# A change to a kernel

A Trainium2 kernel in raw Bass. Each change is traced through the code before it is run; then its result is given, and at the end why.

## The inputs

From the reference program:

~~~python
kernel_name = 'mk_seq_preln_d2_jaxref_r4_fa5cc8'
~~~

The reference program's inputs, by name, type and shape:

~~~text
L0_attn_hidden_states: float32 [16, 512, 256]
L0_attn_w_q: float32 [256, 256]
L0_attn_w_k: float32 [256, 256]
L0_attn_w_v: float32 [256, 256]
L0_attn_w_o: float32 [256, 256]
L0_ffn_fast_b: float32 [16, 16]
L0_ffn_w_fc: float32 [1024, 256]
L0_ffn_w_proj: float32 [256, 1024]
L0_ffn_u: float32 [1024, 16]
L0_ffn_v: float32 [16, 256]
L0_ffn_gate: float32 []
L1_attn_qkv_w: float32 [768, 256]
L1_attn_qkv_b: float32 [768]
L1_attn_out_w: float32 [256, 256]
L1_attn_out_b: float32 [256]
L1_ffn_W_in: float32 [2040, 256]
L1_ffn_b_in: float32 [2040]
L1_ffn_W_out: float32 [256, 2040]
~~~

## The kernel

This version passes the check below. Parts that the changes do not touch are left out, as marked.

~~~python
import concourse.bass as bass
from concourse import mybir
from contextlib import ExitStack
import numpy as np
F32 = mybir.dt.float32
F16 = mybir.dt.float16
ACT = mybir.ActivationFunctionType
ALU = mybir.AluOpType
AX = mybir.AxisListType
P = 128
B, S, D = 16, 512, 256
T = S // P
KD = D // P
H = 16
HD = D // H
HH = P // HD
G = 4
NG = H // G
QSCALE = HD ** -0.5
BLK = 256
F0 = 1024
M0 = F0 // P
PAR, DEPTH = 8, 7
NODES = 2 ** (DEPTH + 1) - 1
INNER = 2 ** DEPTH - 1
LEAVES = NODES - INNER
EPS = 1e-5
RANK = 16
HI, LO = 0, 1
QPART = [HI, HI, LO]
KPART = [HI, LO, HI]
SLOTS = len(QPART)
WS = 64.0
MROW = 96
NMR = 3 * (S // BLK)
KROWS = MROW + NMR
PAIR = 2
PAIRS = B // PAIR
PHASES = 8
ATT = {0: 0, 1: 1, 4: 2, 5: 3}
NATT = len(ATT)
UPD = 6
UNITS = PAIR * M0
TREES = PAIR * PAR
LEAD = {0: 5, 1: 6, 4: 5, 5: 6}
AHEAD = 15
NORM_AT = {11: 0, 12: 1, 13: 2, 15: 3}
LAST_MAX = H - 1 - LEAD[0]
T_AT, QK0_AT, V_AT, QK1_AT = LAST_MAX + 1, LAST_MAX + 2, LAST_MAX + 3, H - 1
def build(nc, t, out):
    ctx = ExitStack()
    with ctx:
        def sb(name, shape, dt=F32):
            return ctx.enter_context(nc.sbuf_tensor(name, shape, dt))
        def sem(name):
            return ctx.enter_context(nc.semaphore(name))
        x = [sb(f"x{q}", [P, T, D]) for q in range(PAIR)]
        h = sb("h", [P, T, D])
        hT = [sb(f"hT{i}", [P, 2, KD, S], F16) for i in range(PAIR)]
        wq = [sb(f"wq{l}", [P, 2, KD, D], F16) for l in range(2)]
        wk = [sb(f"wk{l}", [P, 2, KD, D], F16) for l in range(2)]
        wv = [sb(f"wv{l}", [P, 2, KD, D], F16) for l in range(2)]
        wo = [sb(f"wo{l}", [P, 2, KD, D], F16) for l in range(2)]
        wfc = sb("wfc", [P, 2, KD, F0], F16)
        wpr = sb("wpr", [P, M0, D])
        win = sb("win", [P, 2, KD, PAR, NODES], F16)
        wout = sb("wout", [P, 2, PAR, 2, D], F16)
        bqk = sb("bqk", [P, 4])
        bv = sb("bv", [P, 1, D])
        bo = sb("bo", [P, D])
        bin_ = sb("bin_", [P, PAR, 2])
        binw = sb("binw", [P, PAR, 2])
        anc = sb("anc", [INNER, NODES], F16)
        thr = sb("thr", [P, 2])
# ... lines 75 to 81 left out
        vn = sb("vn", [P, 2, T, H, 2 * HD])
# ... lines 83 to 88 left out
        rden = sb("rden", [P, T, H])
        stats = sb("stats", [P, T, 6])
        mean = sb("mean", [P, T])
        dif = sb("dif", [P, T])
        vpe = sb("vpe", [P, T])
        rstd = sb("rstd", [P, T])
        mhalf = sb("mhalf", [P, T])
        zero = sb("zero", [P, T, 2, 2])
        pr = probs[:].rearrange("p a b c s -> p (a b c) s")
        r2 = pr[:, 0:M0, :]
        rr = pr[:, M0:M0 + 4, :]
        actv = pr[:, 0:4, :].rearrange("p (a b) s -> p a b s", a=2)
        masked = pr[:, 4:8, :].rearrange("p (a b) s -> p a b s", a=2)
        mhi = pr[:, 8:10, :].bitcast(F16).rearrange("p a (b s) -> p a b s", b=2)
        mlo = pr[:, 10:12, :].bitcast(F16).rearrange("p a (b s) -> p a b s", b=2)
        dec = pr[:, 12:13, :].bitcast(F16).rearrange("p o (a s) -> p (o a) s", a=2)
        def flat(lo, hi):
            return pr[:, lo:hi, :].rearrange("p a s -> p (a s)")
        wabs, tgt, tlt, scl, hlf, nhl = flat(0, 4), flat(4, 8), flat(8, 12), flat(12, 14), flat(14, 16), flat(16, 18)
        fbs, uTs, vs, g1 = flat(18, 19)[0:RANK, 0:RANK], flat(19, 21)[0:RANK], flat(21, 22)[0:RANK, 0:D], flat(22, 24)[0:RANK]
        raw_attn = flat(24, 32).rearrange("p (w k n) -> p w k n", w=8, k=KD)
        raw_fc = oT[:].rearrange("p a s -> p (a s)").rearrange("p (k n) -> p k n", k=KD)
        raw_in = qst[:].rearrange("p a s -> p (a s)").bitcast(F32)[:, 0:KD * PAR * NODES].rearrange("p (k n) -> p k n", k=KD)
        raw_out = kst[:].rearrange("p a s -> p (a s)").bitcast(F32).rearrange("p (a l e) -> p a l e", a=PAR, l=2)
        onesf, onesp = h[:, 0, 0:P], h[:, 1, 0:P]
        ps = ctx.enter_context(nc.psum_tensor("ps", [P, 8, S], F32))
        bank = [ps[:, i, :] for i in range(8)]
        w_in = sem("w_in")
        abs_done = sem("abs_done")
        mean_ps = sem("mean_ps")
        tern = sem("tern")
        g1_ps = sem("g1_ps")
        g1_sb = sem("g1_sb")
        low_ps = sem("low_ps")
        ones_set = sem("ones_set")
# ... lines 124 to 157 left out
        aT_ps = sem("aT_ps")
        aT_hi = sem("aT_hi")
        aT_lo = sem("aT_lo")
        proj_ps = sem("proj_ps")
        acc_ps = sem("acc_ps")
        x_upd = sem("x_upd")
        fc_ps = sem("fc_ps")
        relu_rd = sem("relu_rd")
        sq = sem("sq")
        lg_ps = sem("lg_ps")
        out_used = sem("out_used")
        lg_act = sem("lg_act")
        dec_sb = sem("dec_sb")
        sel_ps = sem("sel_ps")
        masked_sb = sem("masked_sb")
        mhi_sb = sem("mhi_sb")
        mlo_sb = sem("mlo_sb")
        y_sb = sem("y_sb")
        y_out = [sem(f"y_out{q}") for q in range(PAIR)]
        block = ctx.enter_context(nc.Block())
        loads = [
            (raw_fc, t["wfcT"].rearrange("(k p) n -> p k n", p=P)),
            (wpr[:], t["wprT"].rearrange("(k p) n -> p k n", p=P)),
            (fbs, t["fast_b"]), (uTs, t["uT"]), (vs, t["v"]), (gate[:], t["gate"]),
            (idf[:], t["idf"]), (idb[:], t["idb"].bitcast(F16)),
            *((raw_attn[:, i], w.rearrange("(k p) n -> p k n", p=P)) for i, w in enumerate(
                (t["wq0"], t["wk0"], t["wv0"], t["wo0"], t["wqkvT"][:, 0:D], t["wqkvT"][:, D:2 * D], t["wqkvT"][:, 2 * D:3 * D], t["wo1T"]))),
            (raw_in, t["winT"].rearrange("(k p) n -> p k n", p=P)),
            (raw_out[0:INNER, :, 0, :], t["woutT"].rearrange("(a n) e -> n a e", n=NODES)[0:INNER]),
            (raw_out[0:LEAVES, :, 1, :], t["woutT"].rearrange("(a n) e -> n a e", n=NODES)[INNER:NODES]),
            (bqk[:], t["bqk"]), (bv[:], t["bv"].rearrange("p (a n) -> p a n", a=1)),
            (bin_[:], t["bin"].rearrange("p (a n) -> p a n", n=2)),
            (anc[:], t["anc"].bitcast(F16)), (bo[:], t["bo"]), (thr[:], t["thr"]),
        ]
        ALL_IN = 16 * (len(loads) - PAIR)
        w_parts = [(raw_attn[:, 4 * l + i], w[l][:, HI], w[l][:, LO]) for l in range(2) for i, w in enumerate((wq, wk, wv, wo))]
        w_parts += [
            (raw_in, *(win[:, p].rearrange("p k a n -> p k (a n)") for p in (HI, LO))),
            (raw_out[0:INNER, :, 0, :], wout[0:INNER, HI, :, 0, :], wout[0:INNER, LO, :, 0, :]),
            (raw_out[0:LEAVES, :, 1, :], wout[0:LEAVES, HI, :, 1, :], wout[0:LEAVES, LO, :, 1, :]),
            (raw_fc, wfc[:, HI], wfc[:, LO]),
        ]
        TERN = 20
        def head_at(ph, i):
            return bank[(2 if ph in (0, PHASES - 1) else 0) + i]
        def max_at(ph, e, tt):
            if ph % 2 == 0 and e < LEAD[ph]:
                return bank[tt % 2]
            return bank[(0, 1, 7)[(e % 2 * (T + 1) + tt) % 3]]
        def mrow_at(ph, p):
            if p == H // 2 - 1:
                return bank[7].bitcast(F16)
            return bank[2 + p if ph % 2 == 0 and p < 2 else 1].bitcast(F16)
        HID = [m if m < 2 else 2 + m % 2 for m in range(UNITS)]
        def tree_summed(eng, b, a, leaf):
            if a % PAR == PAR - 1 and leaf == 1:
                eng.wait_ge(acc_ps, b * (4 * T) + (3 + a // PAR) * T)
            else:
                eng.wait_ge(out_used, b * (PAIR * (2 * PAR - 1)) + (2 * a + leaf + 1 - a // PAR))
        @block.sync
        def _(sp):
            for dst, src in loads[:-PAIR]:
                sp.dma_start(dst, src).then_inc(w_in, 16)
            for q in range(PAIR):
                sp.dma_start(*loads[len(loads) - PAIR + q]).then_inc(y_out[q], 16)
            sp.wait_ge(stack_zero, 4)
            sp.dma_start(kst[MROW:KROWS, :, :], t["krows"].bitcast(F16).rearrange("r (a s) -> r a s", a=H)).then_inc(krows_in, 16)
            def load(b, q, wrap):
                sp.wait_ge(y_out[q], b * 16 + 16)
                sp.dma_start(x[q][:], t["x"][bass.ds(wrap * PAIR + q, 1)].rearrange("o (t p) d -> p (o t) d", p=P)).then_inc(x_in[q], 16)
            def stack_up(m):
                for hf in range(2):
                    for part in (HI, LO):
                        for c, (dst, slots) in enumerate(((qst, QPART), (kst, KPART))):
                            sp.wait_ge((qk_hi, qk_lo)[part], m * 4 + (2 * hf + c + 1))
                            for s in range(SLOTS):
                                if slots[s] == part:
                                    sp.dma_start(dst[s * HD:(s + 1) * HD, hf * HH:(hf + 1) * HH, :],
                                                 parts[:, part, 2 * hf + c, :]).then_inc(stack[hf], 16)
            load(0, 0, 0)
            stack_up(0)
            load(0, 1, 0)
            with sp.Fori(0, PAIRS) as b:
                for n in range(NATT):
                    m = b * NATT + n
                    for p in range(H // 2):
                        sp.wait_ge(mrow_sb, m * (H // 2) + (p + 1))
                        sp.dma_start(qst[MROW:KROWS, 2 * p:2 * p + 2, :],
                                     nrow[:, p % 2, :]).then_inc(mstack[p % 2], 16)
                    if n == NATT - 1:
                        load(b + 1, 0, (b + 1) % PAIRS)
                    stack_up(m + 1)
                load(b + 1, 1, (b + 1) % PAIRS)
            for q in range(PAIR):
                sp.wait_ge(x_in[q], 16 * (PAIRS + 1))
                sp.wait_ge(stack[q], (16 * 2 * SLOTS) * (PAIRS * NATT + 1))
        @block.gpsimd
        def _(pool):
# ... lines 256 to 259 left out
            def rstd_of(b, ph):
                pool.wait_ge(ln_mv, (b * PHASES + ph) * 7 + 7)
                nc.gpsimd.tensor_tensor(rstd[:], vpe[:], mhalf[:], ALU.pow).then_inc(ln_rstd, 1)
            def qk_low(n, c):
                pool.wait_ge(qk_sb, n * 4 + (c + 1))
                nc.gpsimd.tensor_tensor(parts[:, LO, c, :], qk[:, c % 2, :], parts[:, HI, c, :], ALU.subtract).then_inc(qk_lo, 1)
            def split_maxima(b, ph, pairs=range(H // 2)):
                n, l = b * NATT + ATT[ph], ph // 4
                for p in pairs:
                    u = p % 2
                    pool.wait_ge(max_rd, n * (H * T) + (p + 1) * 2 * T)
                    if p >= 2:
                        pool.wait_ge(mrow_ps, n * (H // 2) + (p - 1))
                    a = nmax[:, u, :, :, :] if l == 0 else nmax[:, u, :, 0:1, :].to_broadcast([P, T, 2, 2])
                    q = npart[:, u, :, :, :, :]
                    k = n * (4 * (H // 2)) + 4 * p
                    nc.gpsimd.tensor_tensor(q[:, :, 0, :, :], a, zero[:], ALU.add).then_inc(msplit, 1)
                    pool.wait_ge(msplit, k + 1)
                    nc.gpsimd.tensor_tensor(nres[:, u], a, q[:, :, 0, :, :], ALU.subtract).then_inc(msplit, 1)
                    pool.wait_ge(msplit, k + 2)
                    nc.gpsimd.tensor_tensor(q[:, :, 1, :, :], nres[:, u], zero[:], ALU.add).then_inc(msplit, 1)
                    pool.wait_ge(msplit, k + 3)
                    nc.gpsimd.tensor_tensor(q[:, :, 2, :, :], nres[:, u], q[:, :, 1, :, :], ALU.subtract).then_inc(msplit, 1)
                    if p == 6:
                        rstd_of(b, ph + 1)
                    if l == 1 and p == 3:
                        pool.wait_ge(ln_h, b * (PHASES * T) + (ph + 1) * T)
                        nc.gpsimd.tensor_tensor(x[ph % 2][:], x[ph % 2][:], bo[:].rearrange("p (o d) -> p o d", o=1).to_broadcast([P, T, D]),
                                                ALU.add).then_inc(xb_done, 1)
# ... lines 289 to 292 left out
            for c in range(4):
                qk_low(0, c)
            split_maxima(0, 0, (0,))
            with pool.Fori(0, PAIRS) as b:
                split_maxima(b, 0, range(1, H // 2))
                split_maxima(b, 1)
                rstd_of(b, 3)
                for m in range(UNITS):
                    pool.wait_ge(relu_rd, b * UNITS + (m + 1))
                    nc.gpsimd.tensor_tensor(r2[:, m % M0, :], rr[:, m % 4, :], rr[:, m % 4, :], ALU.mult).then_inc(sq, 1)
                    if m == M0 + 3:
                        rstd_of(b, 4)
                    if m == M0 + 5:
                        qk_low(b * NATT + 2, 0)
                        qk_low(b * NATT + 2, 1)
                qk_low(b * NATT + 2, 2)
                qk_low(b * NATT + 2, 3)
                split_maxima(b, 4)
                split_maxima(b, 5)
                for a in range(TREES):
                    for leaf, rows in ((0, INNER), (1, LEAVES)):
                        pool.wait_ge(mhi_sb, b * (2 * TREES) + (2 * a + leaf + 1))
                        if a >= 2:
                            tree_summed(pool, b, a - 2, leaf)
                        nc.gpsimd.tensor_tensor(mlo[0:rows, a % 2, leaf, :], masked[0:rows, a % 2, leaf, :],
                                                mhi[0:rows, a % 2, leaf, :], ALU.subtract).then_inc(mlo_sb, 1)
                    if a == 2:
                        rstd_of(b, 7)
# ... lines 321 to 325 left out
                    if a == TREES - 1:
                        qk_low((b + 1) * NATT, 2)
                        qk_low((b + 1) * NATT, 3)
                split_maxima(b + 1, 0, (0,))
        @block.scalar
        def _(act):
            act.wait_ge(w_in, ALL_IN)
            nc.scalar.activation(wabs, raw_fc.rearrange("p k n -> p (k n)"), ACT.Abs).then_inc(abs_done, 1)
            act.wait_ge(mean_ps, 2)
            nc.scalar.activation(wabs, wpr[:].rearrange("p k n -> p (k n)"), ACT.Abs).then_inc(abs_done, 1)
            act.wait_ge(g1_ps, 2)
            nc.scalar.activation(g1, ps[0:RANK, 4:6, :].rearrange("p a s -> p (a s)"), ACT.Copy).then_inc(g1_sb, 1)
            for i, (raw, hi, lo) in enumerate(w_parts):
                if i == len(w_parts) - 1:
                    act.wait_ge(tern, TERN)
                nc.scalar.activation(hi, raw, ACT.Copy, scale=WS).then_inc(w_hi, 1)
            def hT_high(b, ph):
                for k in range(KD):
                    act.wait_ge(hT_ps, (b * PHASES + ph) * KD + (k + 1))
                    nc.scalar.activation(hT[ph % 2][:, HI, k, :], head_at(ph, k), ACT.Copy).then_inc(hT_hi, 1)
            def qk_read(b, ph, c):
                n, l = b * NATT + ATT[ph], ph // 4
                act.wait_ge(qk_ps, n * 4 + (c + 1))
                scale = (1.0 if c % 2 else QSCALE) / WS
                bias = bqk[:, c:c + 1] if l else 0.0
                nc.scalar.activation(parts[:, HI, c, :], head_at(ph, c % 2), ACT.Identity, scale=scale, bias=bias).then_inc(qk_hi, 1)
                if c >= 2:
                    act.wait_ge(qk_lo, n * 4 + (c - 1))
                nc.scalar.activation(qk[:, c % 2, :], head_at(ph, c % 2), ACT.Identity, scale=scale, bias=bias).then_inc(qk_sb, 1)
            def values(b, ph):
                n = b * NATT + ATT[ph]
                for j in range(2):
                    act.wait_ge(v_ps, n * 2 + (j + 1))
                    nc.scalar.activation(vn[:, ph % 2, 2 * j:2 * j + 2, :, 0:HD].rearrange("p t a d -> p (t a) d"),
                                         head_at(ph, j).rearrange("p (a d) -> p a d", d=HD), ACT.Copy, scale=1.0 / WS).then_inc(v_sb, 2)
            def mrow_read(b, ph, p):
                n = b * NATT + ATT[ph]
                act.wait_ge(mrow_ps, n * (H // 2) + (p + 1))
                if p >= 2:
                    act.wait_ge(mstack[p % 2], n * (4 * 16) + 16 * (p // 2))
                nc.scalar.activation(nrow[:, p % 2, :], mrow_at(ph, p)[0:2 * NMR, 0:S], ACT.Copy).then_inc(mrow_sb, 1)
            def attention(b, ph):
                n = b * NATT + ATT[ph]
                for s in range(H + G + 1):
                    p = (s + LEAD[ph] - 1) // 2 - 1
                    if (s + LEAD[ph]) % 2 == 1 and p < H // 2:
                        mrow_read(b, ph, p)
                    if s == T_AT + 1:
                        hT_high(b, ph + 1)
                    if ph + 1 in ATT:
                        for c in {QK0_AT + 1: (0, 1), QK1_AT + 1: (2, 3)}.get(s, ()):
                            qk_read(b, ph + 1, c)
                        if s == V_AT + 1 and ph == 0:
                            values(b, ph + 1)
                        if s == AHEAD + 3:
                            mrow_read(b, ph + 1, 0)
                    if s % G == 0 and s >= 2 * G:
                        g = s // G - 2
                        act.wait_ge(pv_step, n * (4 * NG) + 4 * (g + 1))
                        nc.scalar.activation(oT[:, g, :], bank[6], ACT.Copy).then_inc(oT_sb, 1)
                    for hf in range(2):
                        if s < H:
                            g = s // G
                            if s % G == 0 and hf == 0 and g >= 2:
                                act.wait_ge(pv_step, n * (4 * NG) + 4 * (g - 1))
                            act.wait_ge(exp_ps, n * (2 * H) + (2 * s + hf + 1))
                            nc.scalar.activation(probs[:, g % 2, 2 * hf:2 * hf + 2, s % G, :],
                                                 ps[:, 2 + 2 * hf:4 + 2 * hf, :], ACT.Exp).then_inc(exp_rd, 1)
                if ph + 1 in ATT:
                    mrow_read(b, ph + 1, 1)
                for k in range(KD):
                    act.wait_ge(aT_ps, n * KD + (k + 1))
                    nc.scalar.activation(hT[ph % 2][:, HI, k, :], bank[2 + k], ACT.Copy).then_inc(aT_hi, 1)
            def send(b, q):
                act.wait_ge(y_sb, b * (PAIR * T) + (q + 1) * T)
                act.dma_start(out[bass.ds(b * PAIR + q, 1)].rearrange("o (t p) d -> p (o t) d", p=P), x[q][:]).then_inc(y_out[q], 16)
            hT_high(0, 0)
            qk_read(0, 0, 0)
            qk_read(0, 0, 1)
            values(0, 0)
            qk_read(0, 0, 2)
            qk_read(0, 0, 3)
            mrow_read(0, 0, 0)
            with act.Fori(0, PAIRS) as b:
                attention(b, 0)
                attention(b, 1)
                for m in range(UNITS):
                    act.wait_ge(fc_ps, b * UNITS + (m + 1))
                    if m >= 4:
                        act.wait_ge(sq, b * UNITS + (m - 3))
                    nc.scalar.activation(rr[:, m % 4, :], bank[HID[m]], ACT.Relu, scale=1.0 / WS).then_inc(relu_rd, 1)
                    if m == 3:
                        hT_high(b, 3)
                    if m == M0 + 4:
                        hT_high(b, 4)
                    if m == M0 + 5:
                        qk_read(b, 4, 0)
                        qk_read(b, 4, 1)
                qk_read(b, 4, 2)
                qk_read(b, 4, 3)
                mrow_read(b, 4, 0)
                attention(b, 4)
                attention(b, 5)
                for a in range(TREES):
                    for leaf, rows in ((1, LEAVES), (0, INNER)):
                        if leaf:
                            act.wait_ge(lg_ps, b * (2 * TREES) + (2 * a + 2))
                            if a >= 2:
                                act.wait_ge(masked_sb, b * (2 * TREES) + 2 * (a - 1))
                        else:
                            act.wait_ge(dec_sb, b * TREES + (a + 1))
                        nc.scalar.activation(actv[0:rows, a % 2, leaf, :], bank[leaf][0:rows], ACT.Silu, scale=1.0 / WS,
                                             bias=bin_[0:rows, a % PAR, leaf:leaf + 1]).then_inc(lg_act, 1)
# ... lines 439 to 452 left out
                    for leaf, rows in ((0, INNER), (1, LEAVES)):
                        act.wait_ge(masked_sb, b * (2 * TREES) + (2 * a + leaf + 1))
                        if a >= 2:
                            tree_summed(act, b, a - 2, leaf)
                        nc.scalar.activation(mhi[0:rows, a % 2, leaf, :], masked[0:rows, a % 2, leaf, :], ACT.Copy).then_inc(mhi_sb, 1)
                send(b, 1)
                mrow_read(b + 1, 0, 0)
            for q in range(PAIR):
                act.wait_ge(y_out[q], 16 * PAIRS + 16)
        @block.vector
        def _(dve):
            dve.wait_ge(w_in, ALL_IN)
            nc.vector.memset(onesf, 1.0 / D).then_inc(ones_set, 1)
            nc.vector.memset(onesp, 1.0 / F0).then_inc(ones_set, 1)
            nc.vector.memset(vn[:], 1.0).then_inc(ones_set, 1)
            nc.vector.tensor_scalar_mul(bqk[:, 0:4:2], bqk[:, 0:4:2], QSCALE).then_inc(ones_set, 1)
            nc.vector.tensor_scalar_mul(binw[:], bin_[:], WS).then_inc(ones_set, 1)
            step = 0
            def bitlinear(w, K, N, src, seen):
                nonlocal step
                wf = w
                v3 = lambda a: a[:, 0:K * N].rearrange("p (k n) -> p k n", k=K)
                bc = lambda a: a[:, 0:N].rearrange("p (o n) -> p o n", o=1).to_broadcast([P, K, N])
                dve.wait_ge(mean_ps, seen)
                for ins in (
                    lambda: nc.vector.tensor_scalar_max(scl[:, 0:N], src, 1e-5),
                    lambda: nc.vector.tensor_scalar_mul(hlf[:, 0:N], scl[:, 0:N], 0.5),
                    lambda: nc.vector.tensor_scalar_mul(nhl[:, 0:N], scl[:, 0:N], -0.5),
                    lambda: nc.vector.tensor_tensor(v3(tgt), wf, bc(hlf), ALU.is_gt),
                    lambda: nc.vector.tensor_tensor(v3(tlt), wf, bc(nhl), ALU.is_lt),
                    lambda: nc.vector.tensor_tensor(v3(tgt), v3(tgt), v3(tlt), ALU.subtract),
                    lambda: nc.vector.tensor_tensor(v3(tgt), v3(tgt), wf, ALU.subtract),
                    lambda: nc.vector.tensor_tensor(wf, wf, v3(tgt), ALU.add),
                    lambda: nc.vector.tensor_tensor(wf, wf, bc(scl), ALU.mult),
                ):
                    ins().then_inc(tern, 1)
                    step += 1
                    dve.wait_ge(tern, step)
            bitlinear(raw_fc, KD, F0, ps[:, 0:2, :].rearrange("p a s -> p (a s)"), 2)
            bitlinear(wpr[:], M0, D, bank[2][:, 0:D], 3)
            for k in range(KD):
                dve.wait_ge(low_ps, 2 * (k + 1))
                nc.vector.scalar_tensor_tensor(
                    raw_fc[:, k, :], ps[:, [0, 6][k]:[0, 6][k] + 2, :].rearrange("p a s -> p (a s)"), gate[:, 0:1],
                    raw_fc[:, k, :], ALU.mult, ALU.add).then_inc(tern, 1)
                step += 1
            assert step == TERN
            dve.wait_ge(tern, step)
            for i, (raw, hi, lo) in enumerate(w_parts):
                dve.wait_ge(w_hi, i + 1)
                nc.vector.scalar_tensor_tensor(lo, raw, WS, hi, ALU.mult, ALU.subtract).then_inc(w_lo, 1)
            dve.wait_ge(w_lo, len(w_parts))
            for st in (qst, kst):
                nc.vector.memset(st[32:64, :, :], 0.0).then_inc(stack_zero, 1)
                nc.vector.memset(st[64:MROW, :, :], 0.0).then_inc(stack_zero, 1)
            def stats_of(q, tt):
                nc.vector.bn_stats(stats[:, tt, :], x[q][:, tt, :]).then_inc(ln_stats, 1)
            def arrived(b, q):
                dve.wait_ge(x_in[q], b * 16 + 16)
                for tt in range(T):
                    stats_of(q, tt)
            def norm_step(b, ph, step):
                m = b * PHASES + ph
                even, odd = stats[:, :, 0:3], stats[:, :, 3:6]
                if step == 0:
                    dve.wait_ge(ln_stats, m * T + T)
                    nc.vector.tensor_tensor(mean[:], even[:, :, 1], odd[:, :, 1], ALU.add).then_inc(ln_mv, 1)
                    nc.vector.tensor_tensor(dif[:], even[:, :, 1], odd[:, :, 1], ALU.subtract).then_inc(ln_mv, 1)
                    nc.vector.tensor_tensor(vpe[:], even[:, :, 2], odd[:, :, 2], ALU.add).then_inc(ln_mv, 1)
                if step == 1:
                    dve.wait_ge(ln_mv, m * 7 + 3)
                    nc.vector.tensor_scalar(mean[:], mean[:], 0.5, None, ALU.mult).then_inc(ln_mv, 1)
                    nc.vector.tensor_tensor(dif[:], dif[:], dif[:], ALU.mult).then_inc(ln_mv, 1)
                    nc.vector.tensor_scalar(vpe[:], vpe[:], 1.0 / D, EPS, ALU.mult, ALU.add).then_inc(ln_mv, 1)
                if step == 2:
                    dve.wait_ge(ln_mv, m * 7 + 6)
                    nc.vector.scalar_tensor_tensor(vpe[:], dif[:], 0.25, vpe[:], ALU.mult, ALU.add).then_inc(ln_mv, 1)
                if step == 3:
                    dve.wait_ge(ln_rstd, m + 1)
                    for tt in range(T):
                        nc.vector.tensor_scalar(h[:, tt, :], x[ph % 2][:, tt, :], mean[:, tt:tt + 1], rstd[:, tt:tt + 1],
                                                ALU.subtract, ALU.mult).then_inc(ln_h, 1)
            def normalise(b, ph):
                for step in range(4):
                    norm_step(b, ph, step)
            def hT_low(b, ph):
                for k in range(KD):
                    dve.wait_ge(hT_hi, (b * PHASES + ph) * KD + (k + 1))
                    nc.vector.tensor_tensor(hT[ph % 2][:, LO, k, :], head_at(ph, k), hT[ph % 2][:, HI, k, :], ALU.subtract).then_inc(hT_lo, 1)
            def residual(b, ph, tt, ffn):
                if ffn:
                    dve.wait_ge(acc_ps, b * (4 * T) + ((ph - 2) * T + tt + 1))
                    given, scale = bank[4 + tt][:, 0:D], 1.0
                else:
                    dve.wait_ge(proj_ps, (b * NATT + ATT[ph]) * 2 + (tt // 2 + 1))
                    given, scale = bank[4 + tt // 2][:, tt % 2 * D:(tt % 2 + 1) * D], 1.0 / WS
                nc.vector.scalar_tensor_tensor(x[ph % 2][:, tt, :], given, scale, x[ph % 2][:, tt, :], ALU.mult, ALU.add).then_inc(x_upd, 1)
                dve.wait_ge(x_upd, b * (UPD * T) + (ph * T + tt + 1))
                stats_of(ph % 2, tt)
            def values(b, ph):
                n = b * NATT + ATT[ph]
                for tt in range(T):
                    if tt % 2 == 0:
                        dve.wait_ge(v_ps, n * 2 + (tt // 2 + 1))
                    sv = head_at(ph, tt // 2)[:, tt % 2 * D:(tt % 2 + 1) * D].rearrange("p (a d) -> p a d", d=HD)
                    nc.vector.scalar_tensor_tensor(vn[:, ph % 2, tt, :, 0:HD], sv, 1.0 / WS, bv[:, 0, :].rearrange("p (a d) -> p a d", d=HD),
                                                   ALU.mult, ALU.add).then_inc(v_sb, 1)
            def maxima(b, ph, e):
                n, l, p = b * NATT + ATT[ph], ph // 4, e // 2
                if e % 2 == 0 and p >= 2:
                    dve.wait_ge(msplit, n * (4 * (H // 2)) + 4 * (p - 1))
                for tt in range(T):
                    dve.wait_ge(max_ps, n * (H * T) + (T * e + tt + 1))
                    if l == 0:
                        nc.vector.tensor_reduce(nmax[:, p % 2, tt, :, e % 2], max_at(ph, e, tt).rearrange("p (a s) -> p a s", s=BLK),
                                                AX.X, ALU.max, negate=True).then_inc(max_rd, 1)
                    else:
                        nc.vector.tensor_reduce(nmax[:, p % 2, tt, 0, e % 2:e % 2 + 1], max_at(ph, e, tt),
                                                AX.X, ALU.max, negate=True).then_inc(max_rd, 1)
            def attention(b, ph):
                n = b * NATT + ATT[ph]
                for e in range(LEAD[ph], H):
                    maxima(b, ph, e)
                    if e == min(NORM_AT) - 1 and ph == 0:
                        arrived(b, 1)
                    if e in NORM_AT:
                        norm_step(b, ph + 1, NORM_AT[e])
                hT_low(b, ph + 1)
                if ph + 1 in ATT:
                    if ph // 4 == 1:
                        values(b, ph + 1)
                    for e in range(LEAD[ph + 1] - 1):
                        maxima(b, ph + 1, e)
                for tt in range(T):
                    nat = bank[4 + tt % 2].rearrange("p (a c) -> p a c", c=2 * HD)
                    dve.wait_ge(nat_ps, n * T + (tt + 1))
                    nc.vector.reciprocal(rden[:, tt, :], nat[:, :, HD]).then_inc(rden_sb, 1)
                    dve.wait_ge(rden_sb, n * T + (tt + 1))
                    nc.vector.tensor_tensor(h[:, tt, :].rearrange("p (a d) -> p a d", d=HD), nat[:, :, 0:HD],
                                            rden[:, tt, :].rearrange("p (a o) -> p a o", o=1).to_broadcast([P, H, HD]),
                                            ALU.mult).then_inc(attn_sb, 1)
                for k in range(KD):
                    dve.wait_ge(aT_hi, n * KD + (k + 1))
                    nc.vector.tensor_tensor(hT[ph % 2][:, LO, k, :], bank[2 + k], hT[ph % 2][:, HI, k, :], ALU.subtract).then_inc(aT_lo, 1)
                if ph + 1 in ATT:
                    maxima(b, ph + 1, LEAD[ph + 1] - 1)
                if ph // 4 == 1:
                    dve.wait_ge(xb_done, b * PAIR + (ph % 2 + 1))
                for tt in range(T):
                    residual(b, ph, tt, False)
            def output(b, q):
                for tt in range(T):
                    dve.wait_ge(acc_ps, b * (4 * T) + ((2 + q) * T + tt + 1))
                    nc.vector.scalar_tensor_tensor(x[q][:, tt, :], bank[4 + tt][:, 0:D], 1.0 / WS, x[q][:, tt, :],
                                                   ALU.mult, ALU.add).then_inc(y_sb, 1)
            arrived(0, 0)
            normalise(0, 0)
            hT_low(0, 0)
            for e in range(LEAD[0]):
                maxima(0, 0, e)
            with dve.Fori(0, PAIRS) as b:
                attention(b, 0)
                attention(b, 1)
                normalise(b, 3)
                hT_low(b, 3)
                for tt in range(T):
                    residual(b, 2, tt, True)
                normalise(b, 4)
                hT_low(b, 4)
                values(b, 4)
                maxima(b, 4, 0)
                maxima(b, 4, 1)
                for tt in range(T):
                    residual(b, 3, tt, True)
                    if tt < 3:
                        maxima(b, 4, tt + 2)
                attention(b, 4)
                attention(b, 5)
                for a in range(TREES):
# ... lines 632 to 634 left out
                    nc.vector.tensor_scalar(dec[0:INNER, a % 2, :], bank[0][0:INNER], binw[0:INNER, a % PAR, 0:1], 0.0,
                                            ALU.add, ALU.is_gt).then_inc(dec_sb, 1)
                    if a == PAR - 1:
                        hT_low(b, 7)
                    if a == TREES - 4:
                        hT_low(b + 1, 0)
                    for leaf, rows in ((0, INNER), (1, LEAVES)):
# ... lines 642 to 645 left out
                        nc.vector.scalar_tensor_tensor(
                            masked[0:rows, a % 2, leaf, :], bank[2 + leaf][0:rows], thr[0:rows, leaf:leaf + 1],
                            actv[0:rows, a % 2, leaf, :], ALU.is_equal, ALU.mult).then_inc(masked_sb, 1)
                    if a == 3:
                        normalise(b, 7)
# ... lines 651 to 655 left out
                for e in range(2):
                    maxima(b + 1, 0, e)
                output(b, 1)
                for e in range(2, LEAD[0]):
                    maxima(b + 1, 0, e)
        @block.tensor
        def _(pe):
            mm = nc.tensor.matmul
            pe.wait_ge(w_in, ALL_IN)
            pe.wait_ge(ones_set, 5)
            pe.wait_ge(abs_done, 1)
            for j in range(2):
                for k in range(KD):
                    i = mm(bank[j], onesf, wabs[:, k * F0 + j * S:k * F0 + (j + 1) * S], start=k == 0, stop=k == KD - 1)
                i.then_inc(mean_ps, 1)
            pe.wait_ge(abs_done, 2)
            for k in range(M0):
                i = mm(bank[2][:, 0:D], onesp, wabs[:, k * D:(k + 1) * D], start=k == 0, stop=k == M0 - 1)
            i.then_inc(mean_ps, 1)
            for j in range(2):
                mm(bank[4 + j][0:RANK], fbs, uTs[:, j * S:(j + 1) * S], start=True, stop=True).then_inc(g1_ps, 1)
            pe.wait_ge(g1_sb, 1)
            pe.wait_ge(tern, 1)
            for k in range(KD):
                for j in range(2):
                    mm(bank[[0, 6][k] + j], vs[:, k * P:(k + 1) * P], g1[:, j * S:(j + 1) * S],
                       start=True, stop=True).then_inc(low_ps, 1)
            pe.wait_ge(w_lo, len(w_parts))
            pe.wait_ge(krows_in, 16)
            def product(out_ps, w, hf, width, src, before=None, moving=None):
                for k in range(KD):
                    for i, (a, c) in enumerate(((HI, HI), (LO, HI), (HI, LO))):
                        if before:
                            before(k, i)
                        if moving is None:
                            ins = mm(out_ps, w[:, a, k, hf:hf + width], src[:, c, k, :], start=k + i == 0, stop=k == KD - 1 and i == 2)
                        else:
                            ins = mm(out_ps, src[:, c, k, hf:hf + P], w[:, a, k, :], start=k + i == 0, stop=k == KD - 1 and i == 2)
                return ins
            def transposed(b, ph):
                m = b * PHASES + ph
                for tt in range(T):
                    pe.wait_ge(ln_h, m * T + (tt + 1))
                    for k in range(KD):
                        ins = nc.tensor.transpose(head_at(ph, k)[:, tt * P:(tt + 1) * P], h[:, tt, k * P:(k + 1) * P], idf[:])
                        if tt == T - 1:
                            ins.then_inc(hT_ps, 1)
            def hT_ready(b, ph):
                pe.wait_ge(hT_hi, (b * PHASES + ph) * KD + KD)
                pe.wait_ge(hT_lo, (b * PHASES + ph) * KD + KD)
            def qk_unit(b, ph, c, before=0):
                n, l = b * NATT + ATT[ph], ph // 4
                if c == 0:
                    hT_ready(b, ph)
                if c >= 2:
                    pe.wait_ge(v_sb, n * T + 2 * (c - 1))
                    if before:
                        pe.wait_ge(max_rd, n * (H * T) + before * T)
                product(head_at(ph, c % 2), (wq, wk)[c % 2][l], c // 2 * P, P, hT[ph % 2]).then_inc(qk_ps, 1)
            def v_units(b, ph):
                n, l = b * NATT + ATT[ph], ph // 4
                for tt in range(T):
                    if tt % 2 == 0:
                        pe.wait_ge(qk_sb, n * 4 + (tt // 2 + 1))
                    i = product(head_at(ph, tt // 2)[:, tt % 2 * D:(tt % 2 + 1) * D], wv[l], tt * P, P, hT[ph % 2], None, "tokens")
                    if tt % 2:
                        i.then_inc(v_ps, 1)
            def maxima(b, ph, e, tt):
                n = b * NATT + ATT[ph]
                v = T * e + tt
                if v == 0 and ph % 2:
                    pe.wait_ge(v_sb, n * T + T)
                    pe.wait_ge(mrow_sb, n * (H // 2))
                if v == 0 and ph == 4:
                    pe.wait_ge(v_sb, n * T + T)
                if v == {0: 0, 4: T}.get(ph, T * (QK1_AT - AHEAD + 1)):
                    pe.wait_ge(qk_sb, n * 4 + 4)
                if e % HH == 0 and tt == 0:
                    pe.wait_ge(stack[e // HH], n * (16 * 2 * SLOTS) + 16 * 2 * SLOTS)
                if ph % 2 == 0 and e < LEAD[ph]:
                    last = v - 1
                elif e % 2 == 0:
                    last = v - 2
                else:
                    last = v - 1 if tt < 2 else v - 2
                    if tt == 2 and e >= 3 and (ph % 2 or e > LEAD[ph]):
                        pe.wait_ge(mrow_sb, n * (H // 2) + (e - 1) // 2)
                if last > 0:
                    pe.wait_ge(max_rd, n * (H * T) + last)
                mm(max_at(ph, e, tt), qst[0:MROW, e, tt * P:(tt + 1) * P], kst[0:MROW, e, :],
                   start=True, stop=True).then_inc(max_ps, 1)
# ... lines 747 to 771 left out
            def hidden(b, m):
                ph = 2 + m // M0
                if m % M0 == 0:
                    hT_ready(b, ph)
                if m >= 4:
                    pe.wait_ge(relu_rd, b * UNITS + (m - 1))
                product(bank[HID[m]], wfc, m % M0 * P, P, hT[ph % 2]).then_inc(fc_ps, 1)
            def logits(b, a, leaf):
                ph = 6 + a // PAR
                rows = (INNER, LEAVES)[leaf]
                if a % PAR == 0 and leaf == 0:
                    hT_ready(b, ph)
                if a >= 1:
                    pe.wait_ge(lg_act, b * (2 * TREES) + 2 * a)
                product(bank[leaf][0:rows], win[:, :, :, a % PAR, :], leaf * INNER, rows, hT[ph % 2]).then_inc(lg_ps, 1)
# ... lines 787 to 834 left out
                def natural(tt):
                    if tt >= 2:
                        pe.wait_ge(attn_sb, n * T + (tt - 1))
                    for g in range(NG):
                        i = nc.tensor.transpose(bank[4 + tt % 2][:, g * P:(g + 1) * P], oT[:, g, tt * P:(tt + 1) * P], idf[:])
                    i.then_inc(nat_ps, 1)
                def aT_arrives(k, i):
                    if i == 0:
                        pe.wait_ge(aT_hi, n * KD + (k + 1))
                    if i == 2:
                        pe.wait_ge(aT_lo, n * KD + (k + 1))
                def projected(half):
                    for tt in (2 * half, 2 * half + 1):
                        i = product(bank[4 + half][:, tt % 2 * D:(tt % 2 + 1) * D], wo[l], tt * P, P, hT[ph % 2],
                                    None if tt else aT_arrives, "tokens")
                    i.then_inc(proj_ps, 1)
# ... lines 851 to 870 left out
                    maxima(b, nxt, LEAD[nxt] - 1, 0)
                    maxima(b, nxt, LEAD[nxt] - 1, 1)
                projected(0)
                if nxt in ATT:
                    maxima(b, nxt, LEAD[nxt] - 1, 2)
                    maxima(b, nxt, LEAD[nxt] - 1, 3)
                projected(1)
            def project(b, m, tt):
                c = m % M0
                i = mm(bank[4 + tt][:, 0:D], r2[:, c, tt * P:(tt + 1) * P], wpr[:, c, :], start=c == 0, stop=c == M0 - 1)
                if c == M0 - 1:
                    i.then_inc(acc_ps, 1)
            def leave(a, leaf, tt):
                c, rows = a % PAR, (INNER, LEAVES)[leaf]
                for i, (part, w) in enumerate(((mhi, HI), (mhi, LO), (mlo, HI))):
                    ins = mm(bank[4 + tt][:, 0:D], part[0:rows, a % 2, leaf, tt * P:(tt + 1) * P], wout[0:rows, w, c, leaf, :],
                             start=c == 0 and leaf == 0 and i == 0, stop=c == PAR - 1 and leaf == 1 and i == 2)
                return ins
            def tree_sum(b, a):
# ... lines 890 to 911 left out
            with pe.Fori(0, PAIRS) as b:
                attention(b, 0)
                attention(b, 1)
                for m in range(2, UNITS + 1):
                    if m < UNITS:
                        hidden(b, m)
                    if m >= M0 + 7:
                        maxima(b, 4, m - M0 - 7, 0)
                        maxima(b, 4, m - M0 - 7, 1)
                    if m >= 3:
                        c = m - 3
                        pe.wait_ge(sq, b * UNITS + (c + 1))
                        if c % M0 == 0:
                            pe.wait_ge(x_upd, b * (UPD * T) + (2 + c // M0) * T)
                        for tt in range(T):
                            project(b, c, tt)
                        if m >= M0 + 7:
                            maxima(b, 4, m - M0 - 7, 2)
                            maxima(b, 4, m - M0 - 7, 3)
                    if m == 3:
                        pe.wait_ge(relu_rd, b * UNITS + 2)
                        transposed(b, 3)
                    if m == M0 + 4:
                        transposed(b, 4)
                    if m == M0 + 5:
                        qk_unit(b, 4, 0)
                        qk_unit(b, 4, 1)
                    if m == M0 + 6:
                        v_units(b, 4)
                    if m == M0 + 7:
                        qk_unit(b, 4, 2, 1)
                        qk_unit(b, 4, 3, 1)
                pe.wait_ge(sq, b * UNITS + UNITS)
                for tt in range(T):
                    for m in (UNITS - 2, UNITS - 1):
                        project(b, m, tt)
                    if tt < 3:
                        for j in range(T):
                            maxima(b, 4, tt + 2, j)
                    if tt == 0:
                        maxima_row(b, 4, 0)
                attention(b, 4)
# ... lines 954 to 1002 left out
def bits(c):
    return c.astype(np.float16).view(np.uint16)
# ... lines 1005 to 1024 left out
def by_feature(w):
    return w.reshape(-1, H // HH, HH, HD).transpose(0, 1, 3, 2).reshape(-1, D)
def kernel(**inp):
# ... lines 1028 to 1052 left out
    for name, v in data.items():
        arrays[f"in_{name}"] = np.ascontiguousarray(v)
        t[name] = nc.dram_tensor(f"in_{name}", v.shape, mybir.dt.from_np(v.dtype), kind="ExternalInput").ap()
    out = nc.dram_tensor("out_0", (B, S, D), F32, kind="ExternalOutput").ap()
# ... lines 1057 to 1060 left out
~~~

## The check

Each version is built for the chip and then run in the instruction-level simulator with its race detector on. The run must end, and the outputs must be finite and agree with the reference within bounds. A version can fail by a data race, a semaphore race, a deadlock, NaN or inf, wrong values, a read of memory that it has not written, or a refusal by the build. The simulator fills memory that was never written with NaN and refuses most reads of bytes that still belong to an earlier tile.

## Change 1, to the kernel above

~~~diff
--- before.py
+++ after.py
@@ -62,7 +62,8 @@
         wv = [sb(f"wv{l}", [P, 2, KD, D], F16) for l in range(2)]
         wo = [sb(f"wo{l}", [P, 2, KD, D], F16) for l in range(2)]
         wfc = sb("wfc", [P, 2, KD, F0], F16)
-        wpr = sb("wpr", [P, M0, D])
+        wpt = sb("wpt", [P, M0, D], F16)
+        sclb = sb("sclb", [P, D])
         win = sb("win", [P, 2, KD, PAR, NODES], F16)
         wout = sb("wout", [P, 2, PAR, 2, D], F16)
         bqk = sb("bqk", [P, 4])
@@ -95,8 +96,11 @@
         mhalf = sb("mhalf", [P, T])
         zero = sb("zero", [P, T, 2, 2])
         pr = probs[:].rearrange("p a b c s -> p (a b c) s")
-        r2 = pr[:, 0:M0, :]
-        rr = pr[:, M0:M0 + 4, :]
+        rr = pr[:, 0:4, :]
+        r2 = pr[:, 4:8, :]
+        rhi = pr[:, 8:12, :].bitcast(F16).rearrange("p a (b s) -> p (a b) s", b=2)
+        rlo = pr[:, 12:16, :].bitcast(F16).rearrange("p a (b s) -> p (a b) s", b=2)
+        scaled = pr[:, 16:17, :].rearrange("p a s -> p (a s)")
         actv = pr[:, 0:4, :].rearrange("p (a b) s -> p a b s", a=2)
         masked = pr[:, 4:8, :].rearrange("p (a b) s -> p a b s", a=2)
         mhi = pr[:, 8:10, :].bitcast(F16).rearrange("p a (b s) -> p a b s", b=2)
@@ -110,6 +114,7 @@
         raw_fc = oT[:].rearrange("p a s -> p (a s)").rearrange("p (k n) -> p k n", k=KD)
         raw_in = qst[:].rearrange("p a s -> p (a s)").bitcast(F32)[:, 0:KD * PAR * NODES].rearrange("p (k n) -> p k n", k=KD)
         raw_out = kst[:].rearrange("p a s -> p (a s)").bitcast(F32).rearrange("p (a l e) -> p a l e", a=PAR, l=2)
+        raw_pr = vn[:].rearrange("p a t h d -> p (a t h d)")[:, 0:M0 * D].rearrange("p (k n) -> p k n", k=M0)
         onesf, onesp = h[:, 0, 0:P], h[:, 1, 0:P]
         ps = ctx.enter_context(nc.psum_tensor("ps", [P, 8, S], F32))
         bank = [ps[:, i, :] for i in range(8)]
@@ -164,6 +169,10 @@
         fc_ps = sem("fc_ps")
         relu_rd = sem("relu_rd")
         sq = sem("sq")
+        sq_hi = sem("sq_hi")
+        sq_lo = sem("sq_lo")
+        scl_mul = sem("scl_mul")
+        vn_set = sem("vn_set")
         lg_ps = sem("lg_ps")
         out_used = sem("out_used")
         lg_act = sem("lg_act")
@@ -177,7 +186,7 @@
         block = ctx.enter_context(nc.Block())
         loads = [
             (raw_fc, t["wfcT"].rearrange("(k p) n -> p k n", p=P)),
-            (wpr[:], t["wprT"].rearrange("(k p) n -> p k n", p=P)),
+            (raw_pr, t["wprT"].rearrange("(k p) n -> p k n", p=P)),
             (fbs, t["fast_b"]), (uTs, t["uT"]), (vs, t["v"]), (gate[:], t["gate"]),
             (idf[:], t["idf"]), (idb[:], t["idb"].bitcast(F16)),
             *((raw_attn[:, i], w.rearrange("(k p) n -> p k n", p=P)) for i, w in enumerate(
@@ -197,7 +206,7 @@
             (raw_out[0:LEAVES, :, 1, :], wout[0:LEAVES, HI, :, 1, :], wout[0:LEAVES, LO, :, 1, :]),
             (raw_fc, wfc[:, HI], wfc[:, LO]),
         ]
-        TERN = 20
+        TERN = 17
         def head_at(ph, i):
             return bank[(2 if ph in (0, PHASES - 1) else 0) + i]
         def max_at(ph, e, tt):
@@ -299,7 +308,9 @@
                 rstd_of(b, 3)
                 for m in range(UNITS):
                     pool.wait_ge(relu_rd, b * UNITS + (m + 1))
-                    nc.gpsimd.tensor_tensor(r2[:, m % M0, :], rr[:, m % 4, :], rr[:, m % 4, :], ALU.mult).then_inc(sq, 1)
+                    if m >= 4:
+                        pool.wait_ge(sq_lo, b * UNITS + (m - 3))
+                    nc.gpsimd.tensor_tensor(r2[:, m % 4, :], rr[:, m % 4, :], rr[:, m % 4, :], ALU.mult).then_inc(sq, 1)
                     if m == M0 + 3:
                         rstd_of(b, 4)
                     if m == M0 + 5:
@@ -332,7 +343,7 @@
             act.wait_ge(w_in, ALL_IN)
             nc.scalar.activation(wabs, raw_fc.rearrange("p k n -> p (k n)"), ACT.Abs).then_inc(abs_done, 1)
             act.wait_ge(mean_ps, 2)
-            nc.scalar.activation(wabs, wpr[:].rearrange("p k n -> p (k n)"), ACT.Abs).then_inc(abs_done, 1)
+            nc.scalar.activation(wabs, raw_pr.rearrange("p k n -> p (k n)"), ACT.Abs).then_inc(abs_done, 1)
             act.wait_ge(g1_ps, 2)
             nc.scalar.activation(g1, ps[0:RANK, 4:6, :].rearrange("p a s -> p (a s)"), ACT.Copy).then_inc(g1_sb, 1)
             for i, (raw, hi, lo) in enumerate(w_parts):
@@ -409,11 +420,16 @@
             with act.Fori(0, PAIRS) as b:
                 attention(b, 0)
                 attention(b, 1)
+                def square_high(m):
+                    act.wait_ge(sq, b * UNITS + (m + 1))
+                    nc.scalar.activation(rhi[:, m % M0, :], r2[:, m % 4, :], ACT.Copy).then_inc(sq_hi, 1)
                 for m in range(UNITS):
                     act.wait_ge(fc_ps, b * UNITS + (m + 1))
                     if m >= 4:
                         act.wait_ge(sq, b * UNITS + (m - 3))
                     nc.scalar.activation(rr[:, m % 4, :], bank[HID[m]], ACT.Relu, scale=1.0 / WS).then_inc(relu_rd, 1)
+                    if m >= 2:
+                        square_high(m - 2)
                     if m == 3:
                         hT_high(b, 3)
                     if m == M0 + 4:
@@ -421,6 +437,8 @@
                     if m == M0 + 5:
                         qk_read(b, 4, 0)
                         qk_read(b, 4, 1)
+                square_high(UNITS - 2)
+                square_high(UNITS - 1)
                 qk_read(b, 4, 2)
                 qk_read(b, 4, 3)
                 mrow_read(b, 4, 0)
@@ -464,7 +482,6 @@
             dve.wait_ge(w_in, ALL_IN)
             nc.vector.memset(onesf, 1.0 / D).then_inc(ones_set, 1)
             nc.vector.memset(onesp, 1.0 / F0).then_inc(ones_set, 1)
-            nc.vector.memset(vn[:], 1.0).then_inc(ones_set, 1)
             nc.vector.tensor_scalar_mul(bqk[:, 0:4:2], bqk[:, 0:4:2], QSCALE).then_inc(ones_set, 1)
             nc.vector.tensor_scalar_mul(binw[:], bin_[:], WS).then_inc(ones_set, 1)
             step = 0
@@ -489,7 +506,22 @@
                     step += 1
                     dve.wait_ge(tern, step)
             bitlinear(raw_fc, KD, F0, ps[:, 0:2, :].rearrange("p a s -> p (a s)"), 2)
-            bitlinear(wpr[:], M0, D, bank[2][:, 0:D], 3)
+            K, N = M0, D
+            v3 = lambda a: a[:, 0:K * N].rearrange("p (k n) -> p k n", k=K)
+            bc = lambda a: a[:, 0:N].rearrange("p (o n) -> p o n", o=1).to_broadcast([P, K, N])
+            dve.wait_ge(mean_ps, 3)
+            nc.vector.tensor_scalar_max(sclb[:], bank[2][:, 0:D], 1e-5).then_inc(tern, 1)
+            dve.wait_ge(tern, step + 1)
+            nc.vector.tensor_scalar_mul(hlf[:, 0:N], sclb[:], 0.5).then_inc(tern, 1)
+            nc.vector.tensor_scalar_mul(nhl[:, 0:N], sclb[:], -0.5).then_inc(tern, 1)
+            dve.wait_ge(tern, step + 3)
+            nc.vector.tensor_tensor(v3(tgt), raw_pr, bc(hlf), ALU.is_gt).then_inc(tern, 1)
+            nc.vector.tensor_tensor(v3(tlt), raw_pr, bc(nhl), ALU.is_lt).then_inc(tern, 1)
+            dve.wait_ge(tern, step + 5)
+            nc.vector.tensor_tensor(wpt[:], v3(tgt), v3(tlt), ALU.subtract).then_inc(tern, 1)
+            step += 6
+            dve.wait_ge(tern, step)
+            nc.vector.memset(vn[:], 1.0).then_inc(vn_set, 1)
             for k in range(KD):
                 dve.wait_ge(low_ps, 2 * (k + 1))
                 nc.vector.scalar_tensor_tensor(
@@ -542,7 +574,9 @@
             def residual(b, ph, tt, ffn):
                 if ffn:
                     dve.wait_ge(acc_ps, b * (4 * T) + ((ph - 2) * T + tt + 1))
-                    given, scale = bank[4 + tt][:, 0:D], 1.0
+                    given, scale = scaled[:, tt % 2 * D:(tt % 2 + 1) * D], 1.0
+                    nc.vector.tensor_tensor(given, bank[4 + tt][:, 0:D], sclb[:], ALU.mult).then_inc(scl_mul, 1)
+                    dve.wait_ge(scl_mul, b * (2 * T) + ((ph - 2) * T + tt + 1))
                 else:
                     dve.wait_ge(proj_ps, (b * NATT + ATT[ph]) * 2 + (tt // 2 + 1))
                     given, scale = bank[4 + tt // 2][:, tt % 2 * D:(tt % 2 + 1) * D], 1.0 / WS
@@ -613,13 +647,22 @@
             with dve.Fori(0, PAIRS) as b:
                 attention(b, 0)
                 attention(b, 1)
-                normalise(b, 3)
-                hT_low(b, 3)
-                for tt in range(T):
-                    residual(b, 2, tt, True)
-                normalise(b, 4)
-                hT_low(b, 4)
-                values(b, 4)
+                def square_low(c):
+                    dve.wait_ge(sq_hi, b * UNITS + (c + 1))
+                    nc.vector.tensor_tensor(rlo[:, c % M0, :], r2[:, c % 4, :], rhi[:, c % M0, :], ALU.subtract).then_inc(sq_lo, 1)
+                for c in range(UNITS):
+                    square_low(c)
+                    if c == 0:
+                        normalise(b, 3)
+                        hT_low(b, 3)
+                    if c == M0:
+                        for tt in range(T):
+                            residual(b, 2, tt, True)
+                        normalise(b, 4)
+                    if c == M0 + 2:
+                        hT_low(b, 4)
+                    if c == M0 + 4:
+                        values(b, 4)
                 maxima(b, 4, 0)
                 maxima(b, 4, 1)
                 for tt in range(T):
@@ -662,7 +705,7 @@
         def _(pe):
             mm = nc.tensor.matmul
             pe.wait_ge(w_in, ALL_IN)
-            pe.wait_ge(ones_set, 5)
+            pe.wait_ge(ones_set, 4)
             pe.wait_ge(abs_done, 1)
             for j in range(2):
                 for k in range(KD):
@@ -877,7 +920,9 @@
                 projected(1)
             def project(b, m, tt):
                 c = m % M0
-                i = mm(bank[4 + tt][:, 0:D], r2[:, c, tt * P:(tt + 1) * P], wpr[:, c, :], start=c == 0, stop=c == M0 - 1)
+                for part in (rhi, rlo):
+                    i = mm(bank[4 + tt][:, 0:D], part[:, c, tt * P:(tt + 1) * P], wpt[:, c, :],
+                           start=c == 0 and part is rhi, stop=c == M0 - 1 and part is rlo)
                 if c == M0 - 1:
                     i.then_inc(acc_ps, 1)
             def leave(a, leaf, tt):
@@ -920,7 +965,7 @@
                         maxima(b, 4, m - M0 - 7, 1)
                     if m >= 3:
                         c = m - 3
-                        pe.wait_ge(sq, b * UNITS + (c + 1))
+                        pe.wait_ge(sq_lo, b * UNITS + (c + 1))
                         if c % M0 == 0:
                             pe.wait_ge(x_upd, b * (UPD * T) + (2 + c // M0) * T)
                         for tt in range(T):
@@ -941,7 +986,7 @@
                     if m == M0 + 7:
                         qk_unit(b, 4, 2, 1)
                         qk_unit(b, 4, 3, 1)
-                pe.wait_ge(sq, b * UNITS + UNITS)
+                pe.wait_ge(sq_lo, b * UNITS + UNITS)
                 for tt in range(T):
                     for m in (UNITS - 2, UNITS - 1):
                         project(b, m, tt)
~~~

### Trace

1. Inventory, in diff order.
- `wpr` (F32, 8 KiB a partition) goes; `wpt` (F16, 4 KiB) and `sclb` (1 KiB) come.
- In `probs`, `rr` moves to slots 0-3, `r2` shrinks to slots 4-7, `rhi`/`rlo` take 8-11 and 12-15 as F16, `scaled` takes slot 16.
- `raw_pr` is a view of `vn`. New semaphores: `sq_hi`, `sq_lo`, `scl_mul`, `vn_set`.
- `loads[1]` targets `raw_pr`; `TERN` is 17.
- GpSimd writes `r2[:, m % 4]` and waits `sq_lo`. ScalarE takes Abs of `raw_pr` and gets `square_high`.
- VectorE: the `vn` memset moves, the second `bitlinear` is written out, `residual` multiplies by `sclb`, `square_low` is interleaved with phases 2-4.
- TensorE: `ones_set` 4, `project` as two F16 products, `sq` waits become `sq_lo`.

2. Shapes. `vn` is 2·4·16·32 = 4096 floats a partition; `raw_pr` needs 8·256 = 2048. `probs` flattens to 32 slots of 512 floats. Bitcast to F16, four slots give 4·2 = 8 rows of 512, so `rhi[:, c]` with c up to 7 fits. Space shrinks by 3 KiB. Both operands of `project` are F16 in SBUF and the output is F32 PSUM. The `sclb` multiply has one PSUM input, `bank[4 + tt]`, within VectorE's limit.

3. Setup counts. `bitlinear(raw_fc…)` leaves `step` = 9. The written-out part increments once (wait 10), twice (12), twice (14), once, and `step += 6` waits 15. The two low-rank additions make 17, so `assert step == TERN` holds, and ScalarE's wait for 17 before the `raw_fc` split is met. Every read of `sclb`, `hlf`, `nhl`, `tgt`, `tlt` follows a wait on its writer. `ones_set` has four increments left and TensorE waits for 4.

4. Is `raw_pr` still being read when `memset(vn[:], 1.0)` runs? ScalarE's Abs increments `abs_done` to 2, TensorE waits for that before the third `mean_ps`, and VectorE waits for `mean_ps` 3. VectorE's own reads are complete at `tern` 15. Both readers are finished before the memset.

5. Nobody waits on `vn_set`. Can `values(0, 0)` on ScalarE or a PV product reach `vn` before the memset ends? After it VectorE runs the rest of the `tern` work and all the `w_lo` increments; TensorE waits `w_lo` for `len(w_parts)` before any `v_ps`. The PSUM page of the Trainium skill gives VectorE's queue as strict FIFO; ops behind it also wait on `tern` 17 and `w_hi`. The completed later increments therefore cover the memset, and ScalarE waits `v_ps`. The missing waiter is harmless here.

6. Arithmetic. The old weight ended as w + (sign − w), times `scl`, where `scl` varies only along the output column. `bank[2][:, 0:D]` has the same value in all partitions because `onesp` is constant, so scaling the sum by `sclb` afterwards is the same product. ±1 and 0 are exact in F16; `rhi` + `rlo` keeps about 22 bits of the square. Squares of the `hidden` products of normalised rows stay far below F16's limit. `start` is set only for c = 0 with `rhi`, `stop` for c = 7 with `rlo`.

7. Pipeline, first trips. Unit 0: ScalarE relu 0, GpSimd `sq` 1, `square_high(0)` at m = 2 after `fc_ps` 3, `square_low(0)` gives `sq_lo` 1, TensorE m = 3 projects c = 0. VectorE then runs `normalise(b, 3)` and `hT_low(b, 3)`, whose `hT_hi` comes from ScalarE m = 3 after `transposed(b, 3)`, which TensorE issues after that projection. TensorE m = 4 wants `sq_lo` 2, from `square_low(1)` after `hT_low`; its `sq_hi` 2 was given at ScalarE m = 3. No cycle forms. GpSimd m = 4 wants only `sq_lo` 1.

8. Middle trip. `square_low(8)` needs `sq_hi` 9, from ScalarE m = 10 after `fc_ps` 11; `hidden(10)` is issued first in TensorE m = 10. Then `residual(b, 2, …)` wants `acc_ps` from c = 7, in the same TensorE trip, gated by `sq_lo` 8, already given. TensorE m = 11 wants `sq_lo` 9 and `x_upd` 3T: both come. `normalise(b, 4)` wants `rstd_of(b, 4)` at GpSimd m = 11, which needs `relu_rd` 12 and `sq_lo` 8; `hidden(11)` precedes TensorE's blocking wait. Then `square_low(9)` frees c = 9 and `transposed(b, 4)`; `square_low(10)` needs `sq_hi` 11 at ScalarE m = 12, placed before `hT_high(b, 4)`. `hT_low` follows. This closes as well.

9. Last trips. `square_low(12)` precedes `values(b, 4)`, fed by `v_units` at TensorE m = 14 after c = 11. At m = 15 TensorE issues `hidden(15)`, maxima (0,0) and (0,1), c = 12 with `sq_lo` 13, then maxima (0,2), which waits `max_rd`. VectorE must first finish `square_low` 13-15. Does that need TensorE? ScalarE m = 15 needs `fc_ps` 16, already issued; the two trailing `square_high` calls need `sq` 15 and 16, GpSimd m = 14 and 15, which need `sq_lo` 11 and 12 and `qk_sb` 2. All exist, so the maxima then run.

10. Reuse of slots. `r2[:, m % 4]`: `sq_lo` m − 3 means unit m − 4 was read by VectorE, and by ScalarE before it through `sq_hi`. `rr`: `sq` m − 3 as before. `rhi[:, 0]` is rewritten by `square_high(8)` after `fc_ps` 11, which follows TensorE's project of unit 0 at m = 3. `rlo[:, 0]` inherits that order through `sq_hi` 9. At phase 1's end ScalarE waited `aT_ps`, so slots 0-15 are free.

11. `scaled`, slot 16, against phase 4's exponentials. Slots 16 and up are first written at s = 4. Would that overtake `residual(b, 3, …)`? Head 4's row shares a `mrow_sb` transfer with head 5, and `split_maxima` pair 2 waits `max_rd` for six heads. Head 5's maxima stand in VectorE's `attention(b, 4)`, after all four residuals and their `x_upd` waits. Slots 0-15 at s = 0 follow TensorE's projects and `sq_lo` 16. Within `residual`, `scl_mul` counts b·8 + (ph − 2)·4 + tt + 1 match, and half tt % 2 is rewritten after the `x_upd` wait.

12. Left out: parts of `attention`, `maxima_row`, `scores`, `split_maxima`, `tree_sum`, `constants`, `kernel`; any mention of `wpr` or a wait on `ones_set` there cannot be judged.

13. Weighing: no fault follows from the printed lines. The riskiest new access is the unwaited `vn` memset over `raw_pr`, closed by `pe.wait_ge(w_lo, len(w_parts))`; next is `scaled` in slot 16, closed by the six-head `max_rd` wait. The forecast is a pass.

Verdict before the run: it passes the check (chance of passing: 84 in 100).

### Result

The version deadlocked.

~~~text
DeadlockException: Deadlock detected!
simulate(): machine quiescent with 8 timeline(s) still parked — deadlock:
  Core 0: PL waits for DVE, DVE waits for ACT, ACT waits for PL.
  The program has branches, so an instruction said to be still to come may never run.
  Core 0: PL is stuck at I-768 (TensorTensor, kernel.py:271): ln_mv (Sem116) is 21 and must be >= 28. DVE I-3308 (TensorTensor, kernel.py:551) adds 1 on each pass of its loop, and DVE is stuck in that loop at I-3852; 55 more instructions would add to it.
  Core 0: DVE is stuck at I-3852 (TensorTensor, kernel.py:652): sq_hi (Sem154) is 0 and must be >= 1. ACT I-2028 (Activation, kernel.py:425) would add 1, but ACT is stuck at it; 15 more instructions would add to it.
  Core 0: ACT is stuck at I-2028 (Activation, kernel.py:425): sq (Sem153) is 0 and must be >= 1. PL I-774 (TensorTensor, kernel.py:313) would add 1, but comes 2 instructions after I-768, where PL is stuck; 15 more instructions would add to it.
  Core 0: SP is stuck at I-217 (DMACopy, kernel.py:244): qk_hi (Sem126) is 8 and must be >= 9. ACT I-1728 (Activation, kernel.py:362) adds 1 on each pass of its loop, and ACT is stuck in that loop at I-2028; 15 more instructions would add to it.
  Core 0: PE is stuck at I-6772 (RegisterAlu, just before kernel.py:924): sq_lo (Sem155) is 0 and must be >= 1. DVE I-3852 (TensorTensor, kernel.py:652) would add 1, but DVE is stuck at it; 15 more instructions would add to it.
~~~

## Trying a fix

GpSimd is stuck at `pool.wait_ge(ln_mv, (b * PHASES + ph) * 7 + 7)` inside `rstd_of(b, 3)`: 3 · 7 + 7 = 28, and 21 covers phases 0 to 2. That call precedes its `for m in range(UNITS)` loop, so `sq` is 0. ScalarE is in `square_high(0)` wanting `sq` 1, so `sq_hi` is 0. VectorE is in `square_low(0)` wanting `sq_hi` 1. The seven missing `ln_mv` increments come from `normalise(b, 3)`, which the change put behind `square_low(c)` under `if c == 0`. SP and TensorE only wait behind these three. A repair has to issue `normalise(b, 3)` before any `square_low`, as before the change. `hT_low(b, 3)` must stay behind `square_low(0)`, since `transposed(b, 3)` follows TensorE's wait for `sq_lo` 1. Moving `rstd_of` instead would mean interleaving GpSimd anew. `rstd_of(b, 4)` follows unit 11's square, and `normalise(b, 4)` needs no later one.

~~~diff
--- before.py
+++ after.py
@@ -651,8 +651,8 @@
                     dve.wait_ge(sq_hi, b * UNITS + (c + 1))
                     nc.vector.tensor_tensor(rlo[:, c % M0, :], r2[:, c % 4, :], rhi[:, c % M0, :], ALU.subtract).then_inc(sq_lo, 1)
+                normalise(b, 3)
                 for c in range(UNITS):
                     square_low(c)
                     if c == 0:
-                        normalise(b, 3)
                         hT_low(b, 3)
                     if c == M0:
~~~

With `normalise(b, 3)` first, `ln_mv` reaches 28, GpSimd gives `ln_rstd` and enters its square loop, `sq` 1 releases ScalarE, and `sq_hi` 1 releases VectorE. The `hT_low(b, 3)` that follows finds `transposed(b, 3)` reachable. No count or space changes. What remains is what the deadlock could have hidden: a later wait in the interleaved loop, slot 16 of `probs`, or the unwaited `vn` memset. The later trips close when recounted, so a pass is likely. Chance of passing: 84 in 100.

The patched version passed the check.

The run confirms that `normalise(b, 3)` ahead of the loop cures the deadlock, and that the trips behind it close in the simulator; the patched version was not run on a chip. The patch gives up only the place of `square_low(0)` before that normalisation, which could never complete there. The fix section's "A repair has to issue `normalise(b, 3)` before any `square_low`" is too strict: by the printed waits, `rstd_of(b, 3)` placed after unit 0's square in GpSimd's loop would break the cycle too (not run). The pass does not show for a chip that the `vn` memset needs no waiter: `vn_set` still has none, and VectorE could wait for it.

## Why change 1 failed

The deciding rule is that each engine meets its waits in program order, so a call that another engine needs must not stand behind a wait that can be met only after that engine has received what the call gives. Before the change VectorE ran `normalise(b, 3)` first and no `square_low` existed. A chip would hang too (not run); the Trainium skill's page on debugging hangs lists unsatisfiable semaphore waits as a cause.

The trace in hindsight. Step 7 went wrong. It began "Unit 0: ScalarE relu 0, GpSimd `sq` 1", as though GpSimd entered its unit loop free, and concluded "No cycle forms". The hunk for GpSimd prints `rstd_of(b, 3)` as context directly above `for m in range(UNITS):`, and the function's wait is printed in full. Asking who supplies that wait leads to `normalise(b, 3)`, which the same step places after `square_low(0)`. Step 8 did place `rstd_of(b, 4)` in GpSimd's order and listed the `relu_rd` and `sq_lo` counts ahead of it, though not its own `ln_mv` wait; the phase 3 call was never visited. Step 13's "no fault follows from the printed lines" is false for the same reason: every line of the cycle is printed.

Step 9 also misstates a count: at m = 13, `qk_low(b * NATT + 2, …)` waits for `qk_sb` 9 and 10 for b = 0, not 2. That slip does not bear on the failure.

To carry over. When a change puts a new wait ahead of an existing call on one engine, list every semaphore that call increments and who waits for it, then check that none of those waiters, including waits placed just before a loop, must pass before the new wait can be met.
